# A change to a kernel

A Trainium2 kernel in raw Bass. Each change is traced through the code before it is run; then its result is given, and at the end why.

## The inputs

From the reference program:

~~~python
kernel_name = 'mk_adj_preln_d2_adj_r2_c84d4b'
_drawn_inputs = setup_inputs
def setup_inputs(seed: int=0):
    np.random.seed(seed)
    _w = jnp.asarray
    def _rec_inputs():
        import jax
        import jax.numpy as jnp
        _gk = jax.random.key(seed)
        x = -9.806e-05 + 1 * jax.random.normal(jax.random.fold_in(_gk, 1), (4096, 128), jnp.float32)
        _a = jax.random.bernoulli(jax.random.fold_in(_gk, 2), 0.00390625, (4096, 4096))
        _a = jnp.logical_or(_a, jnp.swapaxes(_a, -1, -2))
        _a = jnp.logical_or(_a, jnp.eye(4096, dtype=bool))
        _af = _a.astype(jnp.float32)
        _af = _af * jax.random.uniform(jax.random.fold_in(_gk, 3), (4096, 4096), jnp.float32, 0.05, 1)
        adj = _af
        return (x, adj)
    x, adj = _rec_inputs()
    def _L0_gnn_setup():
        import jax, jax.numpy as jnp
        import numpy as np
        def _lap_mul(A, x):
            d = 1.0 / jnp.sqrt(jnp.sum(A, axis=-1))
            return d[:, None] * (A @ (d[:, None] * x))
        key = jax.random.key(seed)
        k1, k2, k3, k4, k5, k6 = jax.random.split(key, 6)
        N, D_IN, D_OUT = (2048, 128, 128)
        x = jax.random.normal(k1, (N, D_IN), dtype=jnp.float32)
        A = jax.random.uniform(k2, (N, N), dtype=jnp.float32)
        s1 = 1.0 / np.sqrt(D_IN)
        W1 = jax.random.uniform(k3, (D_IN, D_OUT), minval=-s1, maxval=s1, dtype=jnp.float32)
        b1 = jax.random.uniform(k4, (D_OUT,), minval=-s1, maxval=s1, dtype=jnp.float32)
        W2 = jax.random.uniform(k5, (D_IN, D_OUT), minval=-s1, maxval=s1, dtype=jnp.float32)
        b2 = jax.random.uniform(k6, (D_OUT,), minval=-s1, maxval=s1, dtype=jnp.float32)
        return {'x': x, 'A': A, 'W1': W1, 'b1': b1, 'W2': W2, 'b2': b2, 'sigma': 1, 'k': 4}
    _L0_gnn_all = _L0_gnn_setup()
    _L0_gnn_in = {k: v for k, v in _L0_gnn_all.items() if k in ('W1', 'b1', 'W2', 'b2')}
    del _L0_gnn_all
    def _L1_gnn_setup():
        import jax, jax.numpy as jnp
        import numpy as np
        N = 8192
        F_IN = 128
        F_OUT = 128
        key = jax.random.key(seed)
        k1, k2, k3, k4 = jax.random.split(key, 4)
        x = jax.random.normal(k1, (N, F_IN), dtype=jnp.float32)
        adj = jax.random.uniform(k2, (N, N), dtype=jnp.float32)
        bound = 1.0 / np.sqrt(2 * F_IN)
        W = jax.random.uniform(k3, (F_OUT, 2 * F_IN), minval=-bound, maxval=bound, dtype=jnp.float32)
        b = jax.random.uniform(k4, (F_OUT,), minval=-bound, maxval=bound, dtype=jnp.float32)
        return {'x': x, 'adj': adj, 'W': W, 'b': b}
    _L1_gnn_all = _L1_gnn_setup()
    _L1_gnn_in = {k: v for k, v in _L1_gnn_all.items() if k in ('W', 'b')}
    del _L1_gnn_all
    return {'x': x, 'adj': adj, 'L0_gnn_W1': _L0_gnn_in['W1'], 'L0_gnn_b1': _L0_gnn_in['b1'], 'L0_gnn_W2': _L0_gnn_in['W2'], 'L0_gnn_b2': _L0_gnn_in['b2'], 'L1_gnn_W': _L1_gnn_in['W'], 'L1_gnn_b': _L1_gnn_in['b']}
def setup_inputs(seed=0):
    import zlib
    import numpy as np
    out = dict(_drawn_inputs(seed))
    spreads = {}
    factors = {'L0_gnn_W1': 5.883, 'L0_gnn_b1': 8.0, 'L1_gnn_b': 5.22}
    for name, (base, spread) in spreads.items():
        noise = np.random.default_rng([zlib.crc32(name.encode()), seed]).standard_normal(out[name].shape)
        drawn = base * np.exp(spread * noise) if base else spread * noise
        out[name] = jnp.asarray(drawn.astype(out[name].dtype))
    for name, factor in factors.items():
        out[name] = (out[name] * factor).astype(out[name].dtype)
    return out
~~~

## The kernel

This version passes the check below. Parts that the changes do not touch are left out, as marked.

~~~python
from contextlib import ExitStack
import concourse.bass as bass
from concourse import mybir
F32 = mybir.dt.float32
F32R = mybir.dt.float32r
U32 = mybir.dt.uint32
ACT = mybir.ActivationFunctionType
ALU = mybir.AluOpType
AX_X = mybir.AxisListType.X
N = 4096
F = 128
P = 128
QD = 4
R = 32
TILES = N // P
U = 4
GROUPS = TILES // U
GI = U * P
UNIT_COLS = U * R
CHUNK_UNITS = 2
CHUNK_COLS = CHUNK_UNITS * UNIT_COLS
CHUNKS = GROUPS // CHUNK_UNITS
SLOTS = 4
TSLOTS = 4
TOPK = 4
SPREAD = 4
LN_EPS = 1e-5
DMA = 16
def gnn_kernel(nc, x, adj, W1, b1, W2, b2, W, b, out):
    x_v = x.rearrange("(a q u h s) f -> q a h s u f", a=CHUNKS, q=QD, u=U, h=2)
    out_v = out.rearrange("(a q u h s) f -> q h s a u f", a=CHUNKS, q=QD, u=U, h=2)
    adj_v = adj.rearrange("(a m h r) (c q k) -> q r a h m c k", a=CHUNKS, m=QD * U, h=2, c=CHUNKS, q=QD)
# ... lines 33 to 39 left out
    at = nc.dram_tensor("transposed", (GROUPS, GROUPS, P, U * GI), F32).ap()
    ctx = ExitStack()
    with ctx:
# ... lines 43 to 46 left out
        def rounded(name, of, shape, dt=F32R):
            return nc.alloc_sbuf_tensor_at(name, shape, dt, offset=places[of])
        def sem(name):
            return ctx.enter_context(nc.semaphore(name))
        araw = sb("araw", [P, SLOTS, U * QD, CHUNK_COLS])
        tr = sb("tr", [P, TSLOTS, U, GI])
        xs = sb("xs", [P, TILES, F])
        hs = sb("hs", [P, TILES, F])
        ys = sb("ys", [P, TILES, F])
        zt_hi = sb("zt_hi", [P, QD, TILES, R], F32R)
        zt_lo = sb("zt_lo", [P, QD, TILES, R], F32R)
        sq_rows = sb("sq_rows", [P, QD, TILES, R], F32R)
        araw_r = rounded("araw_r", "araw", [P, GROUPS, U, GI])
# ... lines 60 to 66 stand in the diff
        zs_hi = sb("zs_hi", [P, 2, P], F32R)
        zs_lo = sb("zs_lo", [P, 2, P], F32R)
        w1s = sb("w1s", [F, F])
        w2s = sb("w2s", [F, F])
        ws_t = sb("ws_t", [F, F])
        wn_t = sb("wn_t", [F, F])
        bias = sb("bias", [P, F])
# ... lines 74 to 77 left out
        part = sb("part", [P, 2, CHUNKS, U * QD])
        deg = sb("deg", [P, TILES])
        dinv = sb("dinv", [P, TILES])
# ... lines 81 to 97 left out
        hs_g = hs[:].rearrange("p (u g) f -> p g u f", g=GROUPS)
        ys_g = ys[:].rearrange("p (u g) f -> p g u f", g=GROUPS)
        deg_g = deg[:].rearrange("p (u g) -> p g u", g=GROUPS)
        dinv_g = dinv[:].rearrange("p (u g) -> p g u", g=GROUPS)
        idx_even = idx[:].rearrange("p (i two) k -> p i two k", two=2)[:, :, 0]
        idx_g = idx[:].rearrange("p (u g) k -> p g u k", g=GROUPS)
        zt_hi_g = zt_hi[:].rearrange("p q (u g) s -> p g u q s", g=GROUPS)
        zt_lo_g = zt_lo[:].rearrange("p q (u g) s -> p g u q s", g=GROUPS)
        sq_rows_g = sq_rows[:].rearrange("p q (u g) s -> p g u q s", g=GROUPS)
        out_t_m = out_t[:].rearrange("p (u Q r) -> p Q u r", u=U, Q=QD)
        def by_block(flat):
            return flat.rearrange("p (Q u r) -> p Q u r", Q=QD, u=U)
        xs_m = [xs_g[:, g].rearrange("p u (Q r) -> p Q u r", r=R) for g in range(GROUPS)]
        stats = out_t[:, 2 * F:2 * F + TILES * 6].rearrange("p (t k) -> p t k", k=6)
        w_raw = out_t[:, 0:2 * F]
        keys = [araw[:, 2 + i].rearrange("p c k -> p (c k)") for i in range(2)]
        hw_sb = tr[:, 2:4].rearrange("p a b (c f) -> p (a b c) f", f=F)
        blocks, place, key_place, beyond, step = [
            z_st[:, i // 2].rearrange("p (h t k) -> p h t k", h=2, k=TOPK)[:, i % 2] for i in range(5)]
        step = step[:, :, 0:TOPK - 1]
        cand = t_st[:]
        cand_f = t_st[:].rearrange("p k f -> p (k f)")
        def wide(b):
            return b.rearrange("p q t s -> p (q t s)")
        gath = wide(zt_lo[:].bitcast(F32)).rearrange("p (i u k f) -> p i u k f", i=2, u=U, k=TOPK)
        y_hi, y_lo = [wide(b[:]).rearrange("p (t f) -> p t f", f=F) for b in (zt_hi, sq_rows)]
        h_hi, h_lo = ys_r[:], hs_r[:]
# ... lines 125 to 131 stand in the diff
        ps_z = ps[:, 2]
        ps_t = ps[:, 3]
        ps_q = ps[:, 4]
        ps_d = ps[:, 5]
        junk = [ps[:, 6], ps[:, 7]]
        x_in = sem("x_in")
        w_in = sem("w_in")
        bias_in = sem("bias_in")
        consts = sem("consts")
        const_st = sem("const_st")
        a_in = [sem(f"a_in{i}") for i in range(GROUPS)]
        at_out = [sem(f"at_out{i}") for i in range(UT)]
        u_used = sem("u_used")
# ... lines 145 to 152 stand in the diff
        deg_mm = sem("deg_mm")
        deg_done = sem("deg_done")
        sqrt_done = sem("sqrt_done")
        y_ready = sem("y_ready")
        var_ready = sem("var_ready")
        ln_ready = sem("ln_ready")
# ... lines 159 to 172 left out
        zl_done = sem("zl_done")
# ... lines 174 to 177 left out
        zs_ready = sem("zs_ready")
# ... lines 179 to 215 left out
        sd_done = sem("sd_done")
        h2_done = sem("h2_done")
        kept = sem("kept")
        xb_ready = sem("xb_ready")
        chained = sem("chained")
        junk_written = sem("junk_written")
# ... lines 222 to 255 stand in the diff
        CAND = TOPK * DMA
        GATHER = U * TOPK * DMA
        STORE = QD * DMA
        CONSTS = 1 + QD
        def act_sums(g, c):
            return c != CHUNKS - 1 and (c != 1 or g >= 5)
        consumed = []
        n_dve = n_act = 0
        for n, (g, c) in enumerate(part_a):
            n_act += act_sums(g, c)
            n_dve += not act_sums(g, c)
# ... lines 267 to 273 stand in the diff
            STAGE_A.append(max(ends[k] + 4, STAGE_A[-1] + 9))
        STAGE_B = [t + 4 for t in STAGE_A]
        STAGE_C = [t + 7 for t in STAGE_A]
        ADD = [t + LAG for t in ends]
# ... lines 278 to 286 stand in the diff
                eng.wait_ge(x_in, X_IN)
            eng.wait_ge(signal, value)
        def load_first(gp):
# ... lines 290 to 296 stand in the diff
                    for first in range(SPREAD):
                        for q in quarter_pair:
                            gp.dma_start(araw[R * q + first:R * q + R:SPREAD, c],
                                         adj_v[q, first:R:SPREAD, g // 2, g % 2, :, c]).then_inc(a_first_in[c], DMA)
        def flat(x3):
            return x3.rearrange("p u f -> p (u f)")
        @block.sync
        def _(sp):
            for q in range(QD):
                for g in range(GROUPS):
                    sp.dma_start(xs_g[R * q:R * q + R, g], x_v[q, g // 2, g % 2]).then_inc(x_in, DMA)
            sp.dma_start(w_raw, W).then_inc(w_in, DMA)
            sp.dma_start(w2s[:], W2).then_inc(w_in, DMA)
# ... lines 310 to 331 stand in the diff
                    g = sp.snap(g2 % GROUPS)
                    src = at[bass.ds(g, 1), j].rearrange("o p k -> (o p) k")
                else:
                    if g2 > 0:
                        sp.wait_ge(u_used, g2 * GROUPS + ((j if place is None else place) + 1 - GROUPS))
                    src = at[g2 % GROUPS, j]
# ... lines 338 to 345 stand in the diff
            for q in range(QD):
                for g in range(GROUPS):
                    sp.dma_start(xs_g[R * q:R * q + R, g], x_v[q, g // 2, g % 2]).then_inc(x_again, DMA)
            sp.wait_ge(z_done, GROUPS)
            sp.dma_start(bias[:], b2.partition_broadcast(P)).then_inc(bias_in, DMA)
            def keys_store(pair):
                for c in range(4):
                    if c == 0 and not (isinstance(pair, int) and pair == 0):
                        sp.wait_ge(cand_in, pair * CAND)
                    wait_alone(sp, key_ev, pair * 8 + (c + 1))
                    sp.dma_start(keys_lane[:, c * 1024:c * 1024 + 1024], keys[0][:, c * 1024:c * 1024 + 1024]).then_inc(keys_out, DMA)
            keys_store(0)
            sp.wait_ge(t_used, USED1)
            for p in range(2):
# ... lines 360 to 365 stand in the diff
                    load_unit(0, n * CHUNK_UNITS + half)
            with sp.Fori(1 + SLOTS // 2, TILES // 2) as pair:
                keys_store(pair)
            sp.wait_ge(x_b2, TILES // 2 - 1)
            sp.wait_ge(kept, 1)
            sp.dma_start(bias[:], b.partition_broadcast(P)).then_inc(bias_in, DMA)
# ... lines 372 to 379 left out
            for q in range(QD):
                sp.dma_start(table_v[q], hs[R * q:R * q + R]).then_inc(table_out, DMA)
            with sp.Fori(1, GROUPS) as g2:
                for j in range(GROUPS):
                    load_unit(g2, j)
            for j in range(GROUPS):
                load_unit(GROUPS, j)
            with sp.Fori(GROUPS + 1, 2 * GROUPS) as g2:
                for j in range(GROUPS):
                    load_unit(g2, j)
# ... lines 390 to 392 left out
        def _(gp):
# ... lines 394 to 396 left out
            fold_v = fold[:].rearrange("p (a b) -> p a b", b=R)
            for q in range(QD):
                gp.affine_select(out=fold_v, in_=fold_v, compare_op=ALU.not_equal, fill=1.0, base=-R * q,
                                 pattern=[[0, QD], [-1, R]], channel_multiplier=1).then_inc(consts, 1)
                gp.wait_ge(consts, 2 + q)
            def stage_tile(it, par):
                if not (isinstance(it, int) and it < 2):
                    gp.wait_ge(bank_mm, (it - 1) * 4)
                dst_h = zs_hi[:, par].rearrange("p (q s) -> p q s", s=R)
                dst_l = zs_lo[:, par].rearrange("p (q s) -> p q s", s=R)
                gp.tensor_copy(dst_h, zt_hi[:, :, bass.ds(it, 1), :].rearrange("p q o s -> p q (o s)")).then_inc(zs_ready, 1)
                gp.tensor_copy(dst_l, zt_lo[:, :, bass.ds(it, 1), :].rearrange("p q o s -> p q (o s)")).then_inc(zs_ready, 1)
# ... lines 409 to 420 left out
                        bounds_check=P * TILES - 1).then_inc(cand_in, DMA)
            def keep_top(it, par, pair):
                if par:
                    gp.wait_ge(max_done, pair + 1)
                else:
                    gp.wait_ge(cand_used, pair + 1)
# ... lines 427 to 432 stand in the diff
            def add_bias(pair):
                two = xs[:, bass.ds(pair * 2, 2), :]
                return gp.tensor_tensor(two, two, bias[:].unsqueeze(1).broadcast_to([P, 2, F]), ALU.add)
            gp.wait_ge(x_again, X_IN)
            gp.wait_ge(bias_in, 2 * DMA)
            with gp.Fori(1, TILES // 2) as pair:
# ... lines 439 to 444 left out
            add_bias(TILES // 2 - 1).then_inc(kept, 1)
# ... lines 446 to 455 left out
            decoded(gp.tensor_copy(place, idx_even))
            decoded(gp.tensor_scalar(blocks, blocks, float(F), None, ALU.mult))
            decoded(gp.tensor_tensor(step, blocks[:, :, 1:TOPK], blocks[:, :, 0:TOPK - 1], ALU.subtract))
            decoded(gp.tensor_scalar(step, step, -float(F), None, ALU.add))
            decoded(gp.tensor_tensor(key_place, place, blocks[:, :, 0:1].broadcast_to([P, TILES // 2, TOPK]), ALU.add))
            for i in range(1, TOPK):
                decoded(gp.tensor_scalar(beyond, place, float(F * i), None, ALU.is_ge))
                decoded(gp.tensor_tensor(beyond, beyond, step[:, :, i - 1:i].broadcast_to([P, TILES // 2, TOPK]), ALU.mult))
                decoded(gp.tensor_tensor(key_place, key_place, beyond, ALU.add))
            decoded(gp.tensor_copy(idx_even, key_place))
            def gather_group(g, i):
# ... lines 467 to 469 left out
                src = idx_g[:, g] if isinstance(g, int) else idx_g[:, bass.ds(g, 1)].rearrange("p o u k -> p (o u) k")
                gp.tensor_copy(idx_st[:, i].rearrange("p (u k) -> p u k", u=U), src).then_inc(idx_ready, 1)
# ... lines 472 to 478 left out
            def keep_h2(g):
# ... lines 480 to 484 left out
                gp.tensor_tensor(lo, z_st[:], hi.bitcast(F32), ALU.subtract).then_inc(kept, 1)
                x_g = xs_g[:, g] if isinstance(g, int) else xs_g[:, bass.ds(g, 1)].rearrange("p o u f -> p (o u) f")
                gp.tensor_tensor(x_g, x_g, bias[:].unsqueeze(1).broadcast_to([P, U, F]), ALU.add).then_inc(xb_ready, 1)
# ... lines 488 to 501 left out
        def _(act):
# ... lines 503 to 505 left out
            def normalize(g):
                for u in range(U):
                    t = GROUPS * u + g
                    act.activation(hs[:, t], xs[:, t], ACT.Relu, bias=negmr[:, t:t + 1], scale=tmp32[:, t:t + 1]).then_inc(h_done, 1)
# ... lines 510 to 514 left out
            def row_sums(g, c):
# ... lines 516 to 519 left out
                for m in range(QD * U):
                    if n_sums + m >= U:
                        act.wait_ge(junk_written, n_sums + m - U + 1)
                    act.activation(junk[(m // 2) % 2][:, m % 2 * CHUNK_COLS:(m % 2 + 1) * CHUNK_COLS], araw[:, c, m], ACT.Copy,
# ... lines 524 to 527 left out
            def ht_copy(g):
# ... lines 529 to 531 left out
                act.activation(flat(t_st[:]), ps_t, ACT.Copy).then_inc(ht_ev, 1)
            def hw_store(g):
                act.wait_ge(hw_mm, g + 1)
                if g >= 1:
                    act.wait_ge(z_out[(g - 1) % 2], ((g - 1) // 2 + 1) * QD * DMA)
                act.activation(flat(z_st[:]), ps_q, ACT.Copy).then_inc(hw_ev, 1)
                act.wait_ge(hw_ev, g + 1)
                for q in range(QD):
                    act.dma_start(hw_v[q, :, g], z_st[R * q:R * q + R]).then_inc(z_out[g % 2], DMA)
            def root(g):
# ... lines 542 to 548 stand in the diff
                if g >= 1:
                    keep_partial(g - 1)
                ht_copy(g)
                if act_sums(g, 1):
                    row_sums(g, 1)
                if g == 0:
                    normalize(1)
# ... lines 556 to 561 left out
            def finish_first(k):
                g = F1[k]
                act.wait_ge(zt_mm, k + 1)
                if k == 0:
                    for i in range(UT):
                        act.wait_ge(at_out[i], STORED[i])
# ... lines 568 to 570 left out
                act.activation(flat(t_st[:]), ps_t, ACT.Square).then_inc(zt_ev, 1)
# ... lines 572 to 576 left out
                act.activation(sq_rows_g[0:R, g], ps_q[0:R].rearrange("p (u q s) -> p u q s", u=U, q=QD), ACT.Copy).then_inc(qh_done, 1)
                act.wait_ge(sq_done, k + 1)
                act.activation(flat(z_st[R:2 * R]).bitcast(F32R), ps_q[R:2 * R], ACT.Copy).then_inc(qh_done, 1)
# ... lines 580 to 594 left out
            act.wait_ge(t_used, USED1)
            for par in range(2):
                leave(par, par, 0)
            with act.Fori(1, TILES // 2) as pair:
                for par in range(2):
                    leave(pair * 2 + par, par, pair)
            def split_high(g2, place, j=None):
# ... lines 602 to 608 stand in the diff
            vals_f = vals[:].rearrange("p t k -> p (t k)")
            act.wait_ge(s_arg, 1)
            act.activation(vals_f, vals_f, ACT.Sqrt).then_inc(s_root, 1)
            act.wait_ge(s_root, 1)
            act.activation(vals_f, vals_f, ACT.Exp, scale=-0.5).then_inc(s_exp, 1)
            act.wait_ge(deg2, 1)
            act.activation(tmp32[:], tmp32[:], ACT.Sqrt).then_inc(deg2_root, 1)
            for j in range(GROUPS):
                act.wait_ge(y_ready, GROUPS + j + 1)
                act.activation(by_unit(y_hi)[j], by_unit(ys[:])[j], ACT.Copy).then_inc(y_hi_done, 1)
            def evacuate(g, bank, done, base_z):
# ... lines 620 to 622 left out
                act.activation(out_t_m, by_block(acc[bank]), ACT.Copy).then_inc(acc_read, 1)
# ... lines 624 to 626 left out
            def normalize_second(g):
                act.wait_ge(kept, g + 1)
# ... lines 629 to 634 left out
            def transposed_second(g):
                act.wait_ge(zt_mm, g + (GROUPS + 1))
                act.wait_ge(q_mm, g + GROUPS)
                act.activation(flat(t_st[:]), ps_t, ACT.Copy).then_inc(zt_ev, 1)
            def group_second(g, i, first=0, prev=None, before=None):
                for j in range(first, GROUPS):
# ... lines 641 to 651 left out
            group_second(0, 0, first=2)
# ... lines 653 to 656 left out
            for place in range(GROUPS):
                split_high(GROUPS, place)
                if place == 2:
                    evacuate(GROUPS - 1, 1, 0, GROUPS)
                if place == 3:
# ... lines 662 to 665 left out
            def store(g, a, i):
                act.wait_ge(z_done, g + (2 * GROUPS + 1))
                src = (z_st, t_st)[i]
                for q in range(QD):
                    dst = out_v[q, i, :, a] if isinstance(a, int) else out_v[q, i, :, bass.ds(a, 1)].rearrange("s o u f -> s (o u) f")
                    act.dma_start(dst, src[R * q:R * q + R]).then_inc(z_out[i], DMA)
# ... lines 672 to 684 left out
            store(GROUPS - 1, CHUNKS - 1, 1)
        @block.vector
        def _(v):
            count = [0]
            def link(ins):
                count[0] += 1
                ins.then_inc(chained, 1)
                v.wait_ge(chained, count[0])
            v.memset(ident[:], 0.0).then_inc(const_st, 1)
            v.memset(fold[:], 0.0).then_inc(const_st, 1)
            v.memset(neghalf[:], -0.5).then_inc(const_st, 1)
# ... lines 696 to 702 stand in the diff
            link(ins)
            for t in range(TILES):
                ins = v.bn_aggr(out=mv[:, t], in_=stats[:, t])
            link(ins)
            v.tensor_scalar(tmp32[:], mv[:, :, 1], LN_EPS, None, ALU.add).then_inc(var_ready, 1)
# ... lines 708 to 723 stand in the diff
                v.wait_ge(h_done, (g + 1) * U)
                v.tensor_tensor(ys_g[:, g], hs_g[:, g], dinv_g[:, g].unsqueeze(2).broadcast_to([P, U, F]), ALU.mult)\
                    .then_inc(y_ready, 1)
            for n, (g, c) in enumerate(part_a):
                v.wait_ge(a_first_in[c], (g + 1) * PER_LOAD)
                if not act_sums(g, c):
# ... lines 730 to 744 stand in the diff
                        ins = v.tensor_copy(deg_g[R * q:R * q + R, g], ps_d[R * q:R * q + R, q * U:q * U + U])
                    ins.then_inc(deg_done, 1)
                    if not LATE[g]:
                        make_y(g)
            def add_partial(k_f):
                g = F1[k_f]
                v.wait_ge(t_used, TILES_A + ends[k_f])
                v.tensor_tensor(xs_m[g], by_block(acc[(GROUPS + k_f - 1) % 2]), xs_m[g], ALU.add).then_inc(acc_read, 1)
            def make_z(k_f):
# ... lines 754 to 763 left out
                for u in range(U):
                    t = GROUPS * u + g
                    ins = v.scalar_tensor_tensor(z_st[:, u], ps_z[:, u * F:u * F + F], dinv[:, t:t + 1], bias[:], ALU.mult, ALU.add)
                link(ins)
                v.scalar_tensor_tensor(z_st[:], z_st[:], 0.1, z_st[:], ALU.mult, ALU.max).then_inc(z_done, 1)
# ... lines 769 to 773 left out
            def split_sq(k_f):
                g = F1[k_f]
                v.wait_ge(qh_done, 2 * k_f + 2)
                v.tensor_tensor(sq_rows_g[R:2 * R, g], ps_q[R:2 * R].rearrange("p (u q s) -> p u q s", u=U, q=QD),
                                z_st[R:2 * R].rearrange("p u (q s) -> p u q s", s=R), ALU.subtract).then_inc(q_done, 1)
            def stages(before, after):
                for k_f in range(GROUPS):
                    if before < SPLIT_Z[k_f] <= after:
                        split_z(k_f)
                    if before < SPLIT_SQ[k_f] <= after:
                        split_sq(k_f)
                    if k_f + 1 < GROUPS and before < ADD[k_f + 1] <= after:
                        add_partial(k_f + 1)
                    if before < MAKE_Z[k_f] <= after:
                        make_z(k_f)
            for t in range(SPLIT_SQ[-1]):
                stages(t, t + 1)
            v.wait_ge(sq_done, GROUPS)
            v.tensor_scalar(nsq[:], nsq[:], -1.0, None, ALU.mult).then_inc(nsq_done, 1)
# ... lines 793 to 796 left out
            link(v.tensor_scalar(lane_rows[:], i8[:, 0, 0:1], float(TILES), None, ALU.mult))
# ... lines 798 to 836 left out
            link(v.tensor_scalar(vals_f, vals_f, -1.0, 0.0, ALU.mult, ALU.max))
            v.tensor_scalar(vals_f, vals_f, 1e-10, None, ALU.add).then_inc(s_arg, 1)
            def split_low(g2, place, j=None):
                j = place if j is None else j
                wait_alone(v, hi_done, g2 * GROUPS + (place + 1))
                v.tensor_tensor(ring_lo[:, j], ring[:, j], ring_hi[:, place % TSLOTS].bitcast(F32), ALU.subtract).then_inc(lo_done, 1)
            for j in range(2):
                split_low(0, j)
            v.wait_ge(s_exp, 1)
            link(v.tensor_reduce(tmp32[:], vals[:], axis=AX_X, op=ALU.add))
            v.tensor_tensor(tmp32[:], tmp32[:], deg[:], ALU.add).then_inc(deg2, 1)
# ... lines 848 to 854 stand in the diff
            v.tensor_tensor(hs[:], hw_sb, dinv[:].unsqueeze(2).broadcast_to([P, TILES, F]), ALU.mult).then_inc(gw_ready, 1)
            for j in range(GROUPS):
                v.wait_ge(y_hi_done, j + 1)
                v.tensor_tensor(by_unit(y_lo)[j], by_unit(ys[:])[j], by_unit(y_hi)[j].bitcast(F32), ALU.subtract).then_inc(y_lo_done, 1)
            base2 = count[0]
            PER_FINISH2 = TOPK - 1
            def finish_second_a(g, i):
                v.wait_ge(z_mm, g + (GROUPS + 1))
                v.wait_ge(gath_in[i], (g - i) * (GATHER // 2) + GATHER)
                for kk in range(TOPK):
                    for u in range(U):
                        s_k = vals[:, bass.ds(g + GROUPS * u, 1), kk:kk + 1].rearrange("p o k -> p (o k)")
                        own = out_t[:, u * F:u * F + F]
                        before = ps_z[:, u * F:u * F + F] if kk == 0 else own
                        ins = v.scalar_tensor_tensor(own, gath[:, i, u, kk], s_k, before, ALU.mult, ALU.add)
# ... lines 870 to 874 left out
                for u in range(U):
                    x_u = xs[:, bass.ds(g + GROUPS * u, 1), :].rearrange("p o f -> p (o f)")
                    ins = v.scalar_tensor_tensor(x_u, out_t[:, u * F:u * F + F], dinv[:, bass.ds(g + GROUPS * u, 1)], x_u, ALU.mult, ALU.add)
# ... lines 878 to 889 left out
            def finish_second_b(g):
# ... lines 891 to 893 left out
                v.scalar_tensor_tensor(negmr[:, 0:U], mv[:, 0:U, 0], -1.0, tmp32[:, 0:U], ALU.mult, ALU.mult).then_inc(z_done, 1)
# ... lines 895 to 899 left out
            def group_second(g, i, prev, before, first=0):
                for j in range(first, GROUPS):
# ... lines 902 to 909 left out
            def finish_third(g, i):
                v.wait_ge(z_mm, g + (2 * GROUPS + 1))
                if isinstance(g, int):
                    src = xs_g[:, g]
                    v.wait_ge(z_out[i], GROUPS // 2 * QD * DMA)
                else:
                    src = xs_g[:, bass.ds(g, 1)].rearrange("p o u f -> p (o u) f")
                    v.wait_ge(z_out[i], (g - i) * (QD * DMA // 2) + GROUPS // 2 * QD * DMA)
                v.tensor_tensor((z_st, t_st)[i][:], ps_z.rearrange("p (u f) -> p u f", u=U), src, ALU.add).then_inc(z_done, 1)
# ... lines 919 to 925 left out
            group_second(0, 0, None, None, first=2)
# ... lines 927 to 930 left out
            for place in range(GROUPS):
                split_low(GROUPS, place)
                if place == TSLOTS - 1:
# ... lines 934 to 944 left out
        def _(pe):
# ... lines 946 to 948 left out
            pe.transpose(ps_z[:, F:2 * F], w_raw[:, F:2 * F], ident[:]).then_inc(wt_mm, 1)
            def four(dst, lhs, rhs):
                for u in range(U):
                    ins = pe.matmul(dst[:, u * F:u * F + F], lhs[:, u * P:u * P + P], rhs, start=True, stop=True)
                return ins
            def transposes(dst, src):
# ... lines 955 to 972 stand in the diff
                    if g >= 1:
                        pe.wait_ge(ht_ev, g)
                    transposes(ps_t, lambda u: hs[:, GROUPS * u + g]).then_inc(ht_mm, 1)
                    if g >= 2:
                        pe.wait_ge(acc_read, g - 1)
                if c == CHUNKS - 1:
                    pe.wait_ge(ht_ev, g + 1)
                    if g >= 1:
                        pe.wait_ge(hw_ev, g)
                    four(ps_q, flat(t_st[:]), w2s[:]).then_inc(hw_mm, 1)
                    pe.wait_ge(part_dve, consumed[n][0])
                    pe.wait_ge(part_act, consumed[n][1])
                    if g >= 1:
                        pe.wait_ge(deg_done, g)
# ... lines 987 to 998 stand in the diff
            def finish_first_a(k_f):
                pe.wait_ge(acc_read, GROUPS + k_f)
                if k_f >= 1:
                    pe.wait_ge(z_done, k_f)
                for u in range(U):
                    ins = pe.matmul(ps_z[:, u * F:u * F + F], xs_g[:, F1[k_f], u], w1s[:], start=True, stop=True)
# ... lines 1005 to 1010 left out
            def finish_first_c(k_f):
# ... lines 1012 to 1014 left out
                pe.matmul(ps_q, neghalf[:], flat(t_st[:]), start=True, stop=True).then_inc(q_mm, 1)
            def stages(before, after):
                for k_f in range(GROUPS):
                    if before < STAGE_B[k_f] <= after:
                        finish_first_b(k_f)
                    if before < STAGE_C[k_f] <= after:
                        finish_first_c(k_f)
# ... lines 1022 to 1036 stand in the diff
                pe.wait_ge(zs_ready, it * 2 + 2)
                for c in range(8):
                    cols = slice(c * 512, c * 512 + 512)
                    if c % 2 == 0 and not (isinstance(it, int) and it < 1):
                        pe.wait_ge(key_ev, it * 4 + (c // 2 - 3))
                    zh = zt_hi[:].rearrange("p q t s -> p (q t s)")[:, cols]
                    zl = zt_lo[:].rearrange("p q t s -> p (q t s)")[:, cols]
                    sq = sq_rows[:].rearrange("p q t s -> p (q t s)")[:, cols]
                    pe.matmul(ps[:, c], pick[:], sq, start=True, stop=False)
                    pe.matmul(ps[:, c], zs_hi[:, par], zl, start=False, stop=False)
                    pe.matmul(ps[:, c], zs_lo[:, par], zh, start=False, stop=False)
                    ins = pe.matmul(ps[:, c], zs_hi[:, par], zh, start=False, stop=True)
# ... lines 1049 to 1054 stand in the diff
                for par in range(2):
                    distances(pair * 2 + par, par)
            def unit(g2, j, bank, hi, lo, place=None, tiles=range(U)):
                place = j if place is None else place
# ... lines 1059 to 1065 stand in the diff
                    ins = pe.matmul(acc[bank], hi[:, t], t_hi, start=False, stop=place == GROUPS - 1 and i == U - 1)
                if U - 1 in tiles:
                    ins.then_inc(u_used, 1)
            def finish_second_a(g):
                pe.wait_ge(acc_read, g + 2 * GROUPS)
                pe.wait_ge(z_done, g + GROUPS)
                four(ps_z, out_t[:], w2s[:]).then_inc(z_mm, 1)
# ... lines 1073 to 1076 left out
            def finish_second_c(g):
                pe.wait_ge(zt_ev, g + (GROUPS + 1))
                pe.wait_ge(q_done, g + GROUPS)
                four(ps_q, flat(t_st[:]), ws_t[:]).then_inc(q_mm, 1)
            def group_second(g, i, prev, before):
                pe.wait_ge(acc_read, g + (2 * GROUPS - 2))
                for j in range(GROUPS):
                    if isinstance(g, int) and g == 0:
                        pe.wait_ge(y_lo_done, j + 1)
                    unit(g, j, i, y_hi, y_lo)
# ... lines 1087 to 1092 left out
            def finish_third(g):
                pe.wait_ge(acc_read, g + 3 * GROUPS)
                pe.wait_ge(z_done, g + 2 * GROUPS)
                four(ps_z, out_t[:], wn_t[:]).then_inc(z_mm, 1)
            def group_third(g, i, prev):
                pe.wait_ge(acc_read, g + (3 * GROUPS - 2))
                for j in range(GROUPS):
                    unit(g + GROUPS, j, i, h_hi, h_lo)
                    if prev is not None and j == 0:
                        finish_third(prev)
            pe.wait_ge(key_ev, 4 * TILES)
            pe.wait_ge(wt_ev, 2)
            group_second(0, 0, None, None)
            group_second(1, 1, 0, None)
            with pe.Fori(1, GROUPS // 2) as pair:
                for i in range(2):
# ... lines 1109 to 1115 stand in the diff
                    finish_second_a(GROUPS - 1)
                if j == 2:
                    finish_second_c(GROUPS - 2)
                if j == 5:
                    finish_second_b(GROUPS - 1)
            finish_second_c(GROUPS - 1)
# ... lines 1122 to 1128 left out
def kernel(**inputs):
# ... lines 1130 to 1135 left out
    for name in _INS:
        a = _np.ascontiguousarray(inputs[name])
        arrays[f"in_{name}_dram"] = a
        args.append(nc.dram_tensor(f"in_{name}_dram", a.shape, _mybir.dt.from_np(a.dtype), kind="ExternalInput").ap())
    for i, (shape, dtype) in enumerate(_OUTS):
        args.append(nc.dram_tensor(f"out_{i}_dram", shape, _mybir.dt.from_np(_np.dtype(dtype)), kind="ExternalOutput").ap())
# ... lines 1142 to 1144 left out
~~~

## The check

Each version is built for the chip and then run in the instruction-level simulator with its race detector on. The run must end, and the outputs must be finite and agree with the reference within bounds. A version can fail by a data race, a semaphore race, a deadlock, NaN or inf, wrong values, a read of memory that it has not written, or a refusal by the build. The simulator fills memory that was never written with NaN and refuses most reads of bytes that still belong to an earlier tile.

## Change 1, to the kernel above

~~~diff
--- before.py
+++ after.py
@@ -60,7 +60,7 @@
         tr_r = rounded("tr_r", "tr", [P, TSLOTS, U, GI])
         ys_r = rounded("ys_r", "ys", [P, TILES, F])
         hs_r = rounded("hs_r", "hs", [P, TILES, F])
-        units_z = [rounded(f"unit_{z}", z, [P, 2, U, GI], F32) for z in ("zt_hi", "zt_lo")]
+        units_z = [rounded(f"unit_{z}", z, [P, 2, U, GI], F32) for z in ("zt_hi", "zt_lo", "sq_rows")]
         out_t = sb("out_t", [P, GI])
         z_st = sb("z_st", [P, U, F])
         t_st = sb("t_st", [P, U, F])
@@ -125,7 +125,7 @@
         ring = araw[:].rearrange("p a m k -> p (a m k)").rearrange("p (j u k) -> p j u k", j=GROUPS, u=U)
         ring_lo = araw_r[:]
         ring_hi = tr_r[:]
-        units_t = [tr[:, i] for i in range(TSLOTS - 1)] + [z[:, i] for z in units_z for i in range(2)]
+        units_t = [tr[:, i] for i in range(TSLOTS)] + [z[:, i] for z in units_z for i in range(2)]
         UT = len(units_t)
         ps = ctx.enter_context(nc.psum_tensor("ps", [P, 8, 512], F32))
         acc = [ps[:, 0], ps[:, 1]]
@@ -145,8 +145,7 @@
         a_first_in = [sem(f"a_first_in{i}") for i in range(SLOTS)]
         t_ready = sem("t_ready")
         t_used = sem("t_used")
-        diag_ready = sem("diag_ready")
-        diag_used = sem("diag_used")
+        sq_clear = sem("sq_clear")
         part_dve = sem("part_dve")
         part_act = sem("part_act")
         acc_read = sem("acc_read")
@@ -222,34 +221,28 @@
         block = ctx.enter_context(nc.Block())
         part_a = [(g, c) for g in range(GROUPS) for c in range(CHUNKS)]
         UNITS = GROUPS * GROUPS
-        def tile_at(c, place):
-            return place // 2 * GROUPS + 2 * c + place % 2
         def by_unit(tiles):
-            of = tiles.rearrange("p (v w a h) f -> p a v w h f", v=2, w=2, a=CHUNKS, h=2)
-            return [of[:, j // CHUNK_UNITS, j % CHUNK_UNITS] for j in range(GROUPS)]
-        def usable(g, c, half):
-            if c < g // 2:
-                return range(half * U, half * U + U)
-            return range(half * U, half * U + U, 2) if c == g // 2 and g % 2 else range(0)
-        units_a = []
-        for g, c in part_a:
-            for half in range(CHUNK_UNITS):
-                units_a.append((g, c, half, usable(g, c, half)))
-        diagonals = [g + (c >= g // 2) for g, c in part_a]
-        used_after = []
-        for *_, tiles in units_a:
-            used_after.append(len(tiles) + (used_after[-1] if used_after else 0))
-        TILES_A = used_after[-1]
+            of = tiles.rearrange("p (u g) f -> p g u f", g=GROUPS)
+            return [of[:, j] for j in range(GROUPS)]
+        units_a = [(g, j) for g in range(GROUPS) for j in range(GROUPS)]
+        LATE = [U <= g < GROUPS - 1 for g in range(GROUPS)]
+        def late_diag(g, j):
+            return g >= 0 and LATE[g] and j == 0
+        used_after = [None] * len(units_a)
+        TILES_A = 0
+        for n, (g, j) in enumerate(units_a):
+            due = [n] if j < g else []
+            if late_diag(g - 1, j):
+                due.append((g - 1) * GROUPS + g - 1)
+            if j == GROUPS - 1 and not LATE[g]:
+                due.append(g * GROUPS + g)
+            for m in due:
+                TILES_A += U
+                used_after[m] = TILES_A
         STORED = [sum(n % UT == i for n in range(len(units_a))) * DMA for i in range(UT)]
-        units_b = []
-        for g in reversed(range(GROUPS - 1)):
-            for c in range((g + 1) // 2, CHUNKS):
-                for half in range(CHUNK_UNITS):
-                    own = c == g // 2
-                    units_b.append((g, c, half, range(half * U + own, half * U + U, 1 + own)))
-        assert len(units_b) % GROUPS == 0
-        B_IN = len(units_b) // GROUPS * DMA
-        USED1 = TILES_A + sum(len(u[-1]) for u in units_b)
+        units_b = [(g, j) for g in reversed(range(GROUPS - 1)) for j in range(g + 1, GROUPS)]
+        B_IN = [sum(n % GROUPS == i for n in range(len(units_b))) * DMA for i in range(GROUPS)]
+        USED1 = TILES_A + len(units_b) * U
         F1 = [GROUPS - 1] + list(reversed(range(GROUPS - 1)))
         PER_LOAD = QD * SPREAD * DMA
         X_IN = QD * GROUPS * DMA
@@ -267,7 +260,7 @@
             consumed.append((n_dve, n_act))
         ends = [0]
         for g in F1[1:]:
-            ends.append(ends[-1] + CHUNKS * (GROUPS - 1 - g))
+            ends.append(ends[-1] + U * (GROUPS - 1 - g))
         LAG = 7
         STAGE_A = [1]
         for k in range(1, GROUPS):
@@ -278,9 +271,6 @@
         MAKE_Z = [t + LAG for t in STAGE_A]
         SPLIT_Z = [t + 2 + LAG for t in STAGE_B]
         SPLIT_SQ = [t + 2 + LAG for t in STAGE_C]
-        LATE = [U <= g < GROUPS - 1 for g in range(GROUPS)]
-        def late_diag(g, c, half):
-            return g >= 0 and LATE[g] and c == 0 and half == 0
         def wait_alone(eng, signal, value):
             if not isinstance(value, int):
                 value = eng.to_reg(value)
@@ -290,7 +280,6 @@
             for n, (g, c) in enumerate(part_a):
                 if n >= SLOTS:
                     gp.wait_ge(t_ready, CHUNK_UNITS * (n - SLOTS + 1))
-                    gp.wait_ge(diag_ready, diagonals[n - SLOTS])
                     gp.wait_ge(part_dve, consumed[n - SLOTS][0])
                     gp.wait_ge(part_act, consumed[n - SLOTS][1])
                 for quarter_pair in ((0, 2), (1, 3)):
@@ -310,22 +299,22 @@
             sp.dma_start(w1s[:], W1).then_inc(w_in, DMA)
             sp.dma_start(bias[:], b1.partition_broadcast(P)).then_inc(bias_in, DMA)
             def keep_unit(n):
-                g, c, half, _ = units_a[n]
+                g, j = units_a[n]
                 sp.wait_ge(t_ready, n + 1)
-                sp.dma_start(at[g, c * CHUNK_UNITS + half], flat(units_t[n % UT])).then_inc(at_out[n % UT], DMA)
+                sp.dma_start(at[g, j], flat(units_t[n % UT])).then_inc(at_out[n % UT], DMA)
             def load_upper(n):
-                g, c, half, tiles = units_b[n]
+                g, j = units_b[n]
                 slot = n % GROUPS
                 if n < GROUPS:
                     chunk = len(part_a) - CHUNKS + slot // CHUNK_UNITS
                     sp.wait_ge(t_ready, CHUNK_UNITS * (chunk + 1))
-                    sp.wait_ge(diag_ready, diagonals[chunk])
                     sp.wait_ge(part_dve, consumed[chunk][0])
                     sp.wait_ge(part_act, consumed[chunk][1])
                 else:
-                    sp.wait_ge(t_used, TILES_A + sum(len(u[-1]) for u in units_b[:n - GROUPS + 1]))
-                src = at[g, c * CHUNK_UNITS + half].rearrange("p (t k) -> p t k", t=U)
-                sp.dma_start(ring[:, slot, 0:len(tiles)], src[:, tiles[0] - half * U::tiles.step]).then_inc(a_in[slot], DMA)
+                    sp.wait_ge(t_used, TILES_A + U * (n - GROUPS + 1))
+                stored = g * GROUPS + j
+                sp.wait_ge(at_out[stored % UT], (stored // UT + 1) * DMA)
+                sp.dma_start(flat(ring[:, slot]), at[g, j]).then_inc(a_in[slot], DMA)
             def load_unit(g2, j, place=None):
                 if not isinstance(g2, int):
                     sp.wait_ge(u_used, g2 * GROUPS + (j + 1 - GROUPS))
@@ -338,8 +327,6 @@
                 sp.dma_start(flat(ring[:, j]), src).then_inc(a_in[j], DMA)
             for n in range(len(units_a)):
                 keep_unit(n)
-            for i in range(UT):
-                sp.wait_ge(at_out[i], STORED[i])
             for n in range(len(units_b)):
                 load_upper(n)
             sp.wait_ge(z_mm, GROUPS)
@@ -360,6 +347,8 @@
                 sp.wait_ge(z_out[p], GROUPS // 2 * QD * DMA)
             for q in range(QD):
                 sp.dma_start(hw_sb[R * q:R * q + R], hw_tv[q]).then_inc(hw_in, DMA)
+            for i in range(UT):
+                sp.wait_ge(at_out[i], STORED[i])
             for n in range(SLOTS // 2):
                 keys_store(1 + n)
                 for half in range(CHUNK_UNITS):
@@ -427,6 +416,12 @@
                 gp.tensor_copy(vals[:, bass.ds(it, 1), :].rearrange("p o k -> p (o k)"), m8[:, par, 0:TOPK]).then_inc(top_kept, 1)
                 gp.tensor_copy(idx[:, bass.ds(it, 1), :].rearrange("p o k -> p (o k)"), i8[:, par, 0:TOPK]).then_inc(top_kept, 1)
             load_first(gp)
+            for i in range(UT - 2, UT):
+                gp.wait_ge(at_out[i], STORED[i])
+                last = max(n for n in range(len(units_a)) if n % UT == i and used_after[n])
+                gp.wait_ge(t_used, used_after[last])
+            gp.memset(sq_rows[2 * R:P].bitcast(F32), 0.0).then_inc(sq_clear, 1)
+            gp.wait_ge(sq_clear, 1)
             gp.wait_ge(zl_done, GROUPS)
             for par in range(2):
                 stage_tile(par, par)
@@ -542,7 +537,7 @@
                 act.wait_ge(deg_done, g + 1)
                 act.activation(root_deg[:], deg_g[:, g], ACT.Sqrt).then_inc(sqrt_done, 1)
             def keep_partial(g):
-                act.wait_ge(diag_used, g + 1)
+                act.wait_ge(t_used, used_after[g * GROUPS + g])
                 act.activation(xs_m[g], by_block(acc[g % 2]), ACT.Copy).then_inc(acc_read, 1)
             for g in range(GROUPS):
                 row_sums(g, 0)
@@ -602,7 +597,7 @@
                 j = place if j is None else j
                 if not isinstance(g2, int) or g2 * GROUPS + place >= TSLOTS:
                     act.wait_ge(u_used, g2 * GROUPS + (place - TSLOTS + 1))
-                wait_alone(act, a_in[j], g2 * DMA + (B_IN + DMA))
+                wait_alone(act, a_in[j], g2 * DMA + (B_IN[j] + DMA))
                 act.activation(ring_hi[:, place % TSLOTS], ring[:, j], ACT.Copy).then_inc(hi_done, 1)
             for j in range(2):
                 split_high(0, j)
@@ -696,7 +691,6 @@
             link(v.memset(pick[:].bitcast(F32), 0.0))
             v.memset(pick[0:1].bitcast(F32), 1.0)
             v.memset(pick[R:R + 1].bitcast(F32), 1.0)
-            v.memset(sq_rows[2 * R:P].bitcast(F32), 0.0)
             v.wait_ge(x_in, X_IN)
             for t in range(TILES):
                 ins = v.bn_stats(out=stats[:, t], in_=xs[:, t])
@@ -708,16 +702,14 @@
             v.wait_ge(sqrt_done, 1)
             link(v.reciprocal(tmp32[:], tmp32[:]))
             v.scalar_tensor_tensor(negmr[:], mv[:, :, 0], -1.0, tmp32[:], ALU.mult, ALU.mult).then_inc(ln_ready, 1)
-            def transposed(out, slot, off, tiles):
-                src = araw[:, slot, :, off:off + tiles * R].rearrange("p m (t s) -> p t m s", s=R)
-                return v.transpose(out.rearrange("p t (m s) -> p t m s", s=R), src)
             def unit(n):
-                g, c, half, _ = units_a[n]
+                g, j = units_a[n]
                 if n >= UT:
                     v.wait_ge(at_out[n % UT], n // UT * DMA)
                     if used_after[n - UT]:
                         v.wait_ge(t_used, used_after[n - UT])
-                transposed(units_t[n % UT], c, half * UNIT_COLS, U).then_inc(t_ready, 1)
+                src = araw[:, j // CHUNK_UNITS].rearrange("p m (t h s) -> p h t m s", h=CHUNK_UNITS, s=R)[:, j % CHUNK_UNITS]
+                v.transpose(units_t[n % UT].rearrange("p t (m s) -> p t m s", s=R), src).then_inc(t_ready, 1)
             def make_y(g):
                 v.wait_ge(sqrt_done, g + 2)
                 link(v.reciprocal(dinv_g[:, g], root_deg[:]))
@@ -730,15 +722,10 @@
                     if g >= 2:
                         v.wait_ge(deg_mm, g - 1)
                     v.tensor_reduce(part[:, g % 2, c], araw[:, c], axis=AX_X, op=ALU.add).then_inc(part_dve, 1)
-                for half in range(CHUNK_UNITS):
-                    unit(n * CHUNK_UNITS + half)
-                    if late_diag(g - 1, c, half):
+                for j in range(c * CHUNK_UNITS, c * CHUNK_UNITS + CHUNK_UNITS):
+                    unit(g * GROUPS + j)
+                    if late_diag(g - 1, j):
                         make_y(g - 1)
-                if c == g // 2:
-                    if g >= 1:
-                        v.wait_ge(diag_used, g)
-                    own = araw[:, c].rearrange("p m (t h s) -> p h t m s", h=2, s=R)[:, g % 2]
-                    v.transpose(tr[:, TSLOTS - 1].rearrange("p t (m s) -> p t m s", s=R), own).then_inc(diag_ready, 1)
                 if c == CHUNKS - 1:
                     v.wait_ge(deg_mm, g + 1)
                     for q in range(QD):
@@ -848,7 +835,7 @@
             v.wait_ge(deg2_root, 1)
             link(v.reciprocal(dinv[:], tmp32[:]))
             for j in range(GROUPS):
-                v.tensor_tensor(by_unit(ys[:])[j], by_unit(hs[:])[j], by_unit(dinv[:].unsqueeze(2))[j].broadcast_to([P, 2, 2, F]), ALU.mult)\
+                v.tensor_tensor(by_unit(ys[:])[j], by_unit(hs[:])[j], by_unit(dinv[:].unsqueeze(2))[j].broadcast_to([P, U, F]), ALU.mult)\
                     .then_inc(y_ready, 1)
             v.wait_ge(y_ready, 2 * GROUPS)
             v.wait_ge(hw_in, QD * DMA)
@@ -955,18 +942,15 @@
                 for u in range(U):
                     ins = pe.transpose(dst[:, u * F:u * F + F], src(u), ident[:])
                 return ins
-            def first_unit(ready, n, rhs, c, tiles, bank, start, stop):
+            def first_unit(ready, n, rhs, j, bank, start, stop):
                 pe.wait_ge(ready, n)
-                for i, place in enumerate(tiles):
-                    pe.matmul(acc[bank], ys[:, tile_at(c, place)], rhs(i, place),
-                              start=start and i == 0, stop=stop and i == len(tiles) - 1).then_inc(t_used, 1)
+                for i in range(U):
+                    pe.matmul(acc[bank], ys[:, i * GROUPS + j], rhs[:, i], start=start and i == 0, stop=stop and i == U - 1)\
+                        .then_inc(t_used, 1)
             def diagonal(g):
-                pe.wait_ge(diag_ready, g + 1)
                 pe.wait_ge(y_ready, g + 1)
-                for cc in range(CHUNKS):
-                    ins = pe.matmul(acc[g % 2], ys[:, cc * GROUPS + g], tr[:, TSLOTS - 1, cc],
-                                    start=g == 0 and cc == 0, stop=cc == CHUNKS - 1)
-                ins.then_inc(diag_used, 1)
+                n_u = g * GROUPS + g
+                first_unit(t_ready, n_u + 1, units_t[n_u % UT], g, g % 2, g == 0, True)
             for n, (g, c) in enumerate(part_a):
                 if c == 0:
                     pe.wait_ge(h_done, (g + 1) * U)
@@ -987,12 +971,11 @@
                     for cc in range(CHUNKS):
                         ins = pe.matmul(ps_d[:, 0:U * QD], fold[:], part[:, g % 2, cc], start=cc == 0, stop=cc == CHUNKS - 1)
                     ins.then_inc(deg_mm, 1)
-                for half in range(CHUNK_UNITS):
-                    n_u = n * CHUNK_UNITS + half
-                    tiles = units_a[n_u][-1]
-                    if tiles:
-                        first_unit(t_ready, n_u + 1, lambda i, place: units_t[n_u % UT][:, place % U], c, tiles, g % 2, c == 0 and half == 0, False)
-                    if late_diag(g - 1, c, half):
+                for j in range(c * CHUNK_UNITS, c * CHUNK_UNITS + CHUNK_UNITS):
+                    n_u = g * GROUPS + j
+                    if j < g:
+                        first_unit(t_ready, n_u + 1, units_t[n_u % UT], j, g % 2, j == 0, False)
+                    if late_diag(g - 1, j):
                         diagonal(g - 1)
                 if c == CHUNKS - 1 and not LATE[g]:
                     diagonal(g)
@@ -1022,15 +1005,13 @@
                     if before < STAGE_A[k_f] <= after:
                         finish_first_a(k_f)
             k = 0
-            for n, (g, c, half, tiles) in enumerate(units_b):
-                j = GROUPS - 2 - g
-                first = n == 0 or units_b[n - 1][0] != g
-                if first:
-                    pe.wait_ge(acc_read, GROUPS + j - 1)
-                first_unit(a_in[n % GROUPS], (n // GROUPS + 1) * DMA, lambda i, place: ring[:, n % GROUPS, i], c, tiles, (GROUPS + j) % 2,
-                           first, c == CHUNKS - 1 and half == CHUNK_UNITS - 1)
-                stages(k, k + len(tiles))
-                k += len(tiles)
+            for n, (g, j) in enumerate(units_b):
+                bank = (2 * GROUPS - 2 - g) % 2
+                if j == g + 1:
+                    pe.wait_ge(acc_read, 2 * GROUPS - 3 - g)
+                first_unit(a_in[n % GROUPS], (n // GROUPS + 1) * DMA, ring[:, n % GROUPS], j, bank, j == g + 1, j == GROUPS - 1)
+                stages(k, k + U)
+                k += U
             for t in range(USED1 - TILES_A, STAGE_C[-1]):
                 stages(t, t + 1)
             def distances(it, par):
@@ -1049,6 +1030,7 @@
                     if c % 2:
                         ins.then_inc(bank_mm, 1)
             pe.wait_ge(q_done, GROUPS)
+            pe.wait_ge(sq_clear, 1)
             for par in range(2):
                 distances(par, par)
             with pe.Fori(1, TILES // 2) as pair:
@@ -1059,7 +1041,7 @@
                 if 0 in tiles:
                     pe.wait_ge(lo_done, g2 * GROUPS + (place + 1))
                 for i in tiles:
-                    t = tile_at(j // CHUNK_UNITS, j % CHUNK_UNITS * U + i)
+                    t = i * GROUPS + j
                     t_hi, t_lo = ring_hi[:, place % TSLOTS, i], ring_lo[:, j, i]
                     pe.matmul(acc[bank], hi[:, t], t_lo, start=place == 0 and i == 0, stop=False)
                     pe.matmul(acc[bank], lo[:, t], t_hi, start=False, stop=False)
@@ -1109,7 +1091,7 @@
                     group_second(pair * 2 + i, i, pair * 2 + (i - 1), pair * 2 + (i - 2))
             pe.wait_ge(acc_read, 3 * GROUPS - 2)
             for j in range(GROUPS):
-                pe.wait_ge(kept, j // CHUNK_UNITS * 2 + 3)
+                pe.wait_ge(kept, j + 2)
                 unit(GROUPS, j, 0, h_hi, h_lo)
                 if j == 0:
                     finish_second_b(GROUPS - 2)
~~~

### Trace

1. Hunks in order:
- `units_z` gains a 16 KiB F32 alias of `sq_rows`. `units_t` takes all four `tr` slots, so `UT` goes from 7 to 10.
- `diag_ready` and `diag_used` go, `sq_clear` comes.
- A unit becomes `(g, j)` with tiles `i*GROUPS + j`. `used_after` now counts diagonals, `B_IN` becomes a list, and `ends` uses `U` (also 4).
- GpSimd: `load_first` loses its diagonal wait.
- SP: `load_upper` waits for a single store, and the wait on all of `STORED` moves below the `hw_sb` load.
- GpSimd: new memset of `sq_rows[64:128]`.
- ACT: `keep_partial` waits on `t_used`, `split_high` on `B_IN[j]`.
- DVE: the memset and the separate diagonal transpose go. There is a new transpose source and a new broadcast shape.
- PE: `first_unit`, `diagonal`, the `units_b` loop, a `sq_clear` wait, tile index `t`, and the `kept` wait.

2. Does the tile index match the data? `adj_v` columns are `(c q k)` with k = 256. `x_v` rows are `(a q u h s)`, with g = 2a+h and tile 8u+g. So k = (t h s), and half h of chunk c holds tiles 8t + 2c + h. The source `araw[:, j // 2]...[:, j % 2]` gives tiles 8t + j, which is `ys[:, i * GROUPS + j]`, `t = i * GROUPS + j` and `by_unit(...)[j]`. Source and destination are both `[128, 4, 16, 32]` F32 in SBUF. `dinv` per unit is `[P, 4, 1]`, broadcast to `[P, 4, 128]`. The indices agree.

3. Does `used_after` follow PE's issue order? PE issues unit (g, j) if j < g, then the late diagonal at j = 0, and a non-late diagonal after j = 7. The list is built in that order: `used_after[0]` = 4, `[8]` = 8, `[9]` = 12. For late g = 4, units 32 to 35 give 44 to 56, unit 40 gives 60, and `[36]` = 64. `TILES_A` = 4·(28+8) = 144 and `USED1` = 144 + 112 = 256. The Trainium skill, "TensorE: Matmul & The Clock Gate", states that matmuls start and end in program order, so each count names one matmul.

4. Can DVE overwrite a slot that PE still needs, or block on it for ever? `unit(n)` waits `at_out[n % 10] >= n // 10 * 16` and `t_used >= used_after[n - 10]`. The diagonals hold their slots longest:
- n = 0 is reused at 10 = (1,2), and n = 27 at 37 = (4,5). `make_y` comes at the end of their own group.
- n = 36 is reused at 46 = (5,6). `make_y(4)` follows `unit(40)`.
- n = 45 is reused at 55 = (6,7). `make_y(5)` follows `unit(48)`.
- n = 54 and 63 are not reused.

Each `make_y` stands before the blocking wait on DVE, so no cycle forms. `diagonal` waits `t_ready >= 9g + 1` and `y_ready >= g + 1`. Unit (5,4) reads `ys` of group 4 after `diagonal(4)` has waited for it.

5. What went with the removed waits? `gp.wait_ge(t_ready, 2*(n - 3))` now covers the only transposes that read the slot. `v.wait_ge(diag_used, g)` guarded `tr[:, 3]`, which is now covered by the step 4 waits. `keep_partial(g)` waits for the last matmul of `diagonal(g)`. On banks: g = 0 starts in its diagonal and g ≥ 1 starts at j = 0, behind `acc_read >= g - 1`. `diagonal(4)` adds into bank 0 while group 5 is open in bank 1.

6. `load_upper`: there are 28 units, so slots 0 to 3 get 4 loads (`B_IN` 64) and slots 4 to 7 get 3 (48). n = 0 is (6,7), stored 55, `at_out[5] >= 96`. Can a later store fill a count? For (5,6), stored 46, the wait is `at_out[6] >= 80` while store 56 may be in flight. Store 56 is issued after `t_ready >= 57`, and `unit(56)` waited `at_out[6] >= 80`, so the count is unambiguous. n = 8 waits `t_used >= 148` (unit 0 read), and n = 27 waits 224 (unit 19, slot 3). `split_high(0, 0)` waits 80 and j = 4 waits 64, each the next load. Other uses of `B_IN`, if any, are not printed.

7. Does the `hw_sb` load into `tr[:, 2:4]` race with stores 62 and 63, now that the `STORED` wait comes after it? SP waited `z_done >= 8`. That is `make_z(7)` at 123, behind `split_sq(0)` at 17 on DVE, which waits `qh_done >= 2`. ACT raises `qh_done` after `act.wait_ge(at_out[i], STORED[i])` in `finish_first(0)`, now over ten slots. PE's read of slot 3 by `diagonal(7)` lies under `sp.wait_ge(t_used, USED1)`. Both are ordered. `load_unit(0, ·)`, which reads all of `at`, stands below the moved wait.

8. `sq_rows` as slots 8 and 9. The last occupants are 58 = (7,2) and 59 = (7,3). `STORED` = 96 for both, and the memset waits for it and for `used_after[59]`. It writes SBUF on GpSimd, fp32, partitions 64 to 127. Under the name `sq_rows`, ACT writes 0:32 for every g after its `STORED` waits and `zt_mm`, which follows all phase-A matmuls. DVE writes 32:64 after `qh_done`. The three partition ranges are disjoint. `distances` reads only after `q_done >= 8` and `sq_clear >= 1`, so all 128 partitions are written first. The memset's waits depend on DVE, SP and PE work that needs only `load_first`, already issued. `zt_hi` and `zt_lo` (units 54 to 57) fall behind the same ACT waits. The waits of `split_z` are left out.

9. `units_b` on PE: the bank is (14 − g) % 2 and the wait is `acc_read >= 13 − g`. g = 6 takes bank 0 after `keep_partial(6)`. g = 4 takes bank 0 after `add_partial(1)`, value 9. `ends` = 0, 4, 12, 24, 40, 60, 84, 112, and the last equals `USED1 − TILES_A`. A = 1, 10, 19, 28, 44, 64, 88, 116, with B = A+4 and C = A+7. In windows of 4: A0 | B0, C0 | A1 | B1 | C1, A2 | B2 | C2, A3 | B3, in time order throughout. `finish_first_a(1)` at 12 needs `add_partial(1)`, which needs `t_used >= 148` and, before it on DVE, `make_z(0)`, fed by A0. No cycle appears.

10. `kept >= j + 2`: one increment comes from `add_bias`, then one per `keep_h2(g)`, so group j is ready at j + 2 (j = 7 waits 9). `y_lo_done >= j + 1` covers tiles 8i + j. Semaphores grow by two, and the total cannot be formed from the printed lines. SBUF does not grow. The filling of `places` is left out.

11. No fault was found on the printed lines. The riskiest new access is the reuse of `sq_rows` as unit slots with the later GpSimd memset, closed by `gp.wait_ge(at_out[i], STORED[i])`, `gp.wait_ge(t_used, used_after[last])` and `pe.wait_ge(sq_clear, 1)`. Next is the `hw_sb` load, closed through the chain in step 7. The version is expected to pass.

Verdict before the run: it passes the check (chance of passing: 82 in 100).

### Result

The version passed the check. It also gave the right result on a Trainium2 chip.

## Why change 1 passed

A near version failed with a data race:

~~~text
RaceCondition: Serialization hazard (Pool instruction with Q7 core 0 writing SBUF partitions 64-79 then Pool instruction with Q7 core 4 writing SBUF partitions 64-79): the earlier instruction is Pool instruction #523 and engine Pool is only synchronized with Pool instructions through #10 when the current instruction issues; two Q7 cores both reading, or both writing, the same 16 SBUF partitions at the same time can corrupt data and hang the Pool engine (seen on trn2 hardware). Make the Pool engine wait for the earlier instruction's completion before it issues the current one.
Earlier instruction:
[cut]
~~~

From that version to this one:

~~~diff
--- before.py
+++ after.py
@@ -422,4 +422,5 @@
                 gp.wait_ge(t_used, used_after[last])
             gp.memset(sq_rows[2 * R:P].bitcast(F32), 0.0).then_inc(sq_clear, 1)
+            gp.wait_ge(sq_clear, 1)
             gp.wait_ge(zl_done, GROUPS)
             for par in range(2):
~~~

The fragile place is the new GpSimd memset of `sq_rows[2 * R:P]`. It starts at partition 64, unlike the 128-partition Pool instructions printed around it. The message has Q7 core 0 writing partitions 64-79 in the earlier instruction, and core 4 writing them in the next. The earlier one is this memset, because the one line that mends the race waits on `sq_clear`, which only the memset raises. That is likely the first `gp.tensor_copy(dst_h, ...)` of `stage_tile(0, 0)`, into `zs_hi` over all 128 partitions.

The rule comes from the message: two Q7 cores must not both write, or both read, the same 16 partitions at once, and it names partitions rather than bytes. The Trainium skill, "GPSIMD Engine Reference", states that consecutive Pool instructions do not hold the cores back.

In the near version only `gp.wait_ge(zl_done, GROUPS)` stood between the two, and it carries no completion of the memset. `gp.wait_ge(sq_clear, 1)` holds Pool until the memset's own increment fires. Before this change the memset ran on VectorE, so no such pair existed. The near version on a chip: not run.

The trace in hindsight. The forecast rested on slot reuse, semaphore counts and the `sq_clear` wait on PE (steps 4, 6, 7, 8), and those counts recount correctly. Step 7 is false in one clause: `load_unit(0, ·)` does not read all of `at`, because `src = at[g2 % GROUPS, j]` gives only `at[0, j]`, and the other groups are read by later `load_unit` calls. Its conclusion stands, since all of these calls come below the moved wait. Step 8's "needs only `load_first`" is too narrow, because PE's phase A also waits for ACT's `ht_ev` and `hw_ev`. Step 11's list of the lines that close the memset is incomplete, because the near version has all three and still raced. The trace named the memset as the riskiest access but never looked at its GpSimd neighbours. It did not cite `gp.wait_ge(sq_clear, 1)`, the line that separates a pass from the near version's race. Step 8's claim that `zt_hi` and `zt_lo` "fall behind the same ACT waits" rested, for `zt_lo`, on the left-out `split_z`. Step 9's chain through `make_z(0)` also rested on left-out waits. The pass settles, for this build, `split_z`'s ordering, any other uses of `B_IN`, the semaphore total and `places`.

To carry over. When a change adds or moves to GpSimd an instruction that starts at a partition other than 0, look at the next GpSimd instruction that writes the same 16-partition groups, even in another tensor. Check that Pool waits for the first instruction's completion in between, by a wait or an explicit drain.
